# A change to a kernel

A Trainium2 kernel in raw Bass. Each change is traced through the code before it is run; then its result is given, and at the end why.

## The inputs

From the reference program:

~~~python
kernel_name = 'mk_metaformer_d2_conv_nhwc256_r4_02ba76'
~~~

The reference program's inputs, by name, type and shape:

~~~text
x: float32 [16, 16, 8, 64]
L0_conv_in_w: float32 [64, 192]
L0_conv_in_b: float32 [192]
L0_conv_out_w: float32 [64, 64]
L0_conv_out_b: float32 [64]
L0_conv_gamma: float32 [64]
L0_conv_beta: float32 [64]
L0_ffn_gate_w: float32 [64, 16]
L0_ffn_gate_b: float32 [16]
L0_ffn_w1: float32 [16, 64, 128]
L0_ffn_w2: float32 [16, 64, 128]
L0_ffn_w3: float32 [16, 128, 64]
L1_conv_in_w: float32 [64, 192]
L1_conv_in_b: float32 [192]
L1_conv_out_w: float32 [64, 64]
L1_conv_out_b: float32 [64]
L1_conv_gamma: float32 [64]
L1_conv_beta: float32 [64]
L1_ffn_Wg: float32 [64, 8]
L1_ffn_bg: float32 [8]
L1_ffn_W1: float32 [8, 64, 256]
L1_ffn_b1: float32 [8, 256]
L1_ffn_W2: float32 [8, 256, 64]
L1_ffn_b2: float32 [8, 64]
~~~

## The kernel

This version passes the check below. Parts that the changes do not touch are left out, as marked.

~~~python
import concourse.bass as bass
from concourse import mybir
from contextlib import ExitStack
H, W, B, D = 16, 16, 8, 64
P = 128
GB = 2
GROUPS = B // GB
LAYERS = 2
UNITS = LAYERS * GROUPS
TOK = GB * H * W
HALF = H * W // P
TILES = GB * HALF
SEQ = 16
NSEQ = TOK // SEQ
PAD = SEQ + 1
SCAN = NSEQ * PAD + 1
EXPERTS = (16, 8)
STEPS = EXPERTS
PAIRS = tuple(e // 2 for e in EXPERTS)
# ... lines 20 to 24 left out
def layer(u):
    return u // GROUPS
def steps_before(u):
    return sum(STEPS[layer(v)] for v in range(u))
def pairs_before(u):
    return steps_before(u) // 2
def adds_before(u):
# ... lines 32 to 39 stand in the diff
    l, e = pair // PAIRS[0], 2 * (pair % PAIRS[0])
    return next(c for c, (layer_, first, end) in enumerate(UP_CHUNKS) if layer_ == l and first <= e < end)
def schedule():
    slots = [(-1, j) for j in range(BEFORE)] + [(u, j) for u in range(UNITS) for j in range(SLOTS)]
    plan, me_before, me_last = {}, {}, None
    a = [0] * UNITS
    b, e, x = list(a), list(a), list(a)
    def first(done, stages):
        return next((v for v in range(UNITS) if done[v] < stages), UNITS)
    for u, j in slots:
        here = []
        a_was, b_was, e_was, x_was = list(a), list(b), list(e), list(x)
        for v in range(UNITS):
            if a[v] == A_STAGES or (v and not a[v] and a_was[v - 1] < A_PERIOD):
# ... lines 54 to 60 stand in the diff
            here.append(("B", v, b[v]))
            b[v] += 1
        v, w = first(e, E_STAGES), first(x, X_STAGES)
        x_open = w == u - 1 and j >= X_FROM
        e_open = v < UNITS and v <= u + 1 and b_was[v] == B_STAGES
# ... lines 66 to 69 left out
        if x_goes:
            if not x[w]:
                me_before["X", w], me_last = me_last, ("X", w)
            here.append(("X", w, x[w]))
            x[w] += 1
        elif e_open:
            for _ in range(E_STAGES - e[v] if j == SLOTS - 1 and v == u + 1 else 1):
                if not e[v]:
                    me_before["E", v], me_last = me_last, ("E", v)
                here.append(("E", v, e[v]))
                e[v] += 1
        if (u, j) == (-1, BEFORE - 1):
            while e[0] < E_STAGES:
                if not e[0]:
# ... lines 84 to 90 stand in the diff
    assert first(a, A_STAGES) == first(b, B_STAGES) == first(e, E_STAGES) == UNITS and first(x, X_STAGES) == UNITS - 1
    return ([plan[-1, j] for j in range(BEFORE)], [[plan[u, j] for j in range(SLOTS)] for u in range(UNITS)],
            me_before)
def metaformer(nc, x, L0_conv_in_w, L0_conv_in_b, L0_conv_out_w, L0_conv_out_b, L0_conv_gamma, L0_conv_beta,
# ... lines 95 to 100 left out
    ACT = mybir.ActivationFunctionType
    conv_in_w, conv_in_b = (L0_conv_in_w, L1_conv_in_w), (L0_conv_in_b, L1_conv_in_b)
# ... lines 103 to 110 stand in the diff
        def sb(name, shape, dt=fp32):
            return ctx.enter_context(nc.sbuf_tensor(name, shape, dt))
        def sem(name):
            return ctx.enter_context(nc.semaphore(name))
# ... lines 115 to 122 stand in the diff
        in_lo = sb("in_lo", [P, LAYERS, 3, P], fp32r)
        out_raw = sb("out_raw", [P, LAYERS, D])
        out_scaled = sb("out_scaled", [P, LAYERS, D])
        out_hi = sb("out_hi", [P, LAYERS, D], fp32r)
        out_lo = sb("out_lo", [P, LAYERS, D], fp32r)
        gate_raw = sb("gate_raw", [P, LAYERS, 16])
        gate_hi = sb("gate_hi", [P, LAYERS, 16], fp32r)
        gate_lo = sb("gate_lo", [P, LAYERS, 16], fp32r)
        vectors = sb("vectors", [LAYERS, 6 * D + 16])
        wide = sb("wide", [LAYERS, 7, P])
        columns = sb("columns", [P, 7, LAYERS])
        half_bias = sb("half_bias", [P, 3, LAYERS])
        expert_rows = sb("expert_rows", [20, P])
        expert_bias = sb("expert_bias", [P, 20])
        out_bias = sb("out_bias", [D, LAYERS])
# ... lines 138 to 142 left out
        down0 = sb("down0", [P, 16, D])
        down1 = sb("down1", [P, 8, 2, D])
        stats = {n: sb(f"stats_{n}", [P, TILES, 6]) for n in "abe"}
# ... lines 146 to 152 stand in the diff
        tanh_f = sb("tanh_f", [P, TOK])
        tanh_i = sb("tanh_i", [P, TOK])
# ... lines 155 to 157 left out
        lam_h = sb("lam_h", [P, SCAN])
        add_w = sb("add_w", [P, SCAN])
# ... lines 160 to 166 stand in the diff
        logits_t = sb("logits_t", [16, TOK])
        logits = sb("logits", [P, TILES, 16])
        best = sb("best", [P, TILES, 8])
        best_at = sb("best_at", [P, TILES, 8], u32)
        best_atf = sb("best_atf", [P, TILES, 2])
        margin = sb("margin", [P, TILES])
        tanh_m = sb("tanh_m", [P, TILES])
        shares = sb("shares", [P, TILES, 2])
        pick = sb("pick", [P, 2, TILES, 16])
        gates = sb("gates", [P, TILES, 16])
# ... lines 177 to 184 left out
        DOWN = ctx.enter_context(nc.psum_tensor("DOWN", [P, TOK], fp32))
        MA, MB, ME = (ctx.enter_context(nc.psum_tensor(n, [P, TOK], fp32)) for n in ("MA", "MB", "ME"))
# ... lines 187 to 190 left out
        def tiles(t):
            return t.rearrange("p (t n) -> p t n", t=TILES)
        def body(t):
            return t[:, 0:NSEQ * PAD].rearrange("p (s n) -> p s n", n=PAD)[:, :, 1:PAD]
        def by_image(ap):
            return ap.rearrange("p (i s) n -> p i s n", i=GB)
        def turned(ap):
            return ap.rearrange("p (i s) n -> p i n s", i=GB)
        def square(t):
            return t.rearrange("p (i s n) -> p i s n", i=GB, s=H)
        s_x = [sem("rows_loaded_first"), sem("rows_loaded_others")]
        s_small = [sem(f"conv_weights_loaded{l}") for l in range(LAYERS)]
        s_up = [sem(f"up_loaded{c}") for c in range(len(UP_CHUNKS))]
        s_down = [sem(f"down_loaded{l}") for l in range(LAYERS)]
        s_vectors = sem("vectors_loaded")
        s_expert_rows = sem("expert_rows_loaded")
        s_zeroed = sem("vector_rows_zeroed")
        s_const = sem("constants_ready")
# ... lines 209 to 217 left out
        s_columns = sem("columns_ready")
        s_dve = sem("vector_chain")
# ... lines 220 to 226 stand in the diff
        s_proj = sem("projections_done")
        s_tanh_f = sem("tanh_f_ready")
# ... lines 229 to 243 left out
        s_conv = sem("conv_residual_done")
        s_lg = sem("logits_product")
# ... lines 246 to 252 stand in the diff
        s_gatec = sem("gates_copied")
        s_gsent = [sem(f"gates_sent{k}") for k in range(2)]
# ... lines 255 to 264 left out
        s_exit = sem("exit_residual_done")
        s_out = sem("rows_stored")
        N0 = steps_before(GROUPS)
# ... lines 268 to 272 left out
        def each_slot(u):
            per = SLOTS // STEPS[layer(u)]
# ... lines 275 to 290 stand in the diff
                for k in range(2):
                    part = slice(k * D, (k + 1) * D)
                    if l == 0:
                        for n, w in enumerate((L0_ffn_w1, L0_ffn_w2)):
                            sp.dma_start(up_raw[part, e, n, :], w[e, :, :].rearrange("e d h -> d e h")).then_inc(s_up[c], 16)
# ... lines 296 to 305 stand in the diff
            sp.dma_start(expert_rows[16:20, :], L1_ffn_b2.rearrange("(q k) o -> q (k o)", k=2)).then_inc(s_expert_rows, 16)
            def load_up1():
                sp.wait_ge(s_split, PAIRS[0])
                load_up(2)
            def broadcast_gates(u):
                sp.wait_ge(s_gatec, u + 1)
                e = EXPERTS[layer(u)]
                sp.dma_start(gates_dram[u, 0:e, :], gates_t[0:e, :]).then_inc(s_gsent[u % 2], 16)
                sp.wait_ge(s_gsent[u % 2], 16 * (u // 2 + 1))
                if u >= 2:
                    sp.wait_ge(s_pm, pairs_before(u - 1))
                by_pair = gates_dram[u, 0:e, :].rearrange("(q k) n -> k q n", k=2)
                for k in range(2):
                    sp.dma_start(gates_b[k * D:(k + 1) * D, u % 2, 0:e // 2, :],
                                 by_pair[k:k + 1, :, :].broadcast_to([D, e // 2, TOK])).then_inc(s_gback[u % 2], 16)
# ... lines 321 to 328 stand in the diff
                    load_up1()
                if u >= GROUPS + 2:
# ... lines 331 to 337 stand in the diff
            def link(ins):
                chain[0] += 1
                ins.then_inc(s_pool, 1)
                pool.wait_ge(s_pool, chain[0])
            nc.gpsimd.memset(vectors[:, :], 0.0).then_inc(s_zeroed, 1)
# ... lines 343 to 349 stand in the diff
                last = nc.gpsimd.memset(t[:, 0:SCAN:PAD], 0.0)
            last.then_inc(s_pads, 1)
# ... lines 352 to 362 stand in the diff
                pool.wait_ge(s_hi, pair + 1)
                wait_up(pool, pair)
                nc.gpsimd.tensor_tensor(lo[:, e, :, :], up_raw[:, e, :, :], hi[:, e, :, :].bitcast(fp32),
                                        ALU.subtract).then_inc(s_split, 1)
# ... lines 367 to 390 stand in the diff
                    return
                pool.wait_ge(s_pm, q + 1)
# ... lines 393 to 395 left out
                nc.gpsimd.tensor_tensor(t, t, weighted[:, q % 2, :], ALU.add).then_inc(s_sum, 1)
            def stages(slot):
                for part, u, k in slot:
                    if part == "A":
                        scans(u, k)
                    elif part == "B":
                        conv(u, k)
                    elif part == "E":
# ... lines 404 to 413 left out
            for u in range(UNITS):
                for i, slot in each_slot(u):
                    if i % 2 == 0:
                        if i >= 4:
                            add_pair(u, i // 2 - 2)
                        elif u:
                            add_pair(u - 1, PAIRS[layer(u - 1)] + i // 2 - 2)
# ... lines 421 to 423 left out
                        pair += 1
            for i in (-2, -1):
# ... lines 426 to 473 stand in the diff
                        act.wait_ge(s_lam, 2 * u)
                    else:
# ... lines 476 to 489 stand in the diff
                        act.wait_ge(s_gated, u)
                    else:
                        act.wait_ge(s_pads, 1)
                    nc.scalar.activation(by_image(body(lam_w)), square(tanh_f[:, :]), ACT.Copy, bias=0.5,
                                         scale=0.5).then_inc(s_lam, 1)
# ... lines 495 to 501 stand in the diff
                    nc.scalar.activation(turned(body(add_h)), by_image(body(add_w)), ACT.Copy).then_inc(s_add_h, 1)
                    nc.scalar.activation(turned(body(lam_h)), square(tanh_f[:, :]), ACT.Copy, bias=0.5,
                                         scale=0.5).then_inc(s_lam, 1)
# ... lines 505 to 517 stand in the diff
                    else:
                        act.wait_ge(s_outb_ready, LAYERS)
                    nc.scalar.activation(conv_y[:, :], MB[0:D, :], ACT.Identity,
                                         bias=out_bias[:, l:l + 1]).then_inc(s_yc, 1)
# ... lines 522 to 546 stand in the diff
                    nc.scalar.activation(gates_t[0:e, :], ME[0:e, :], ACT.Copy).then_inc(s_gatec, 1)
            def step(u, i):
# ... lines 549 to 551 left out
                if layer(u) == 0:
# ... lines 553 to 555 left out
                else:
# ... lines 557 to 559 left out
                    nc.scalar.activation(hidden[:, n % 4, 0, :], UP[:, a, :], ACT.Gelu,
                                         bias=expert_bias[:, 2 * i:2 * i + 1])
                    act.wait_ge(s_upb, n + 1)
                    nc.scalar.activation(hidden[:, n % 4, 1, :], UP[:, a + 1, :], ACT.Gelu,
                                         bias=expert_bias[:, 2 * i + 1:2 * i + 2]).then_inc(s_hid1, 1)
            def stages(slot):
                for part, u, k in slot:
                    if part == "A":
                        scans(u, k)
                    elif part == "B":
                        conv(u, k)
                    elif part == "E":
# ... lines 572 to 589 left out
        def _(dve):
            chain = [0]
            def link(ins):
                chain[0] += 1
                ins.then_inc(s_dve, 1)
                dve.wait_ge(s_dve, chain[0])
            def make_columns():
                dve.wait_ge(s_vectors, 16 * 5 * LAYERS)
                dve.wait_ge(s_zeroed, 2)
# ... lines 599 to 605 left out
                nc.vector.tensor_copy(wide[:, GATE_B, 0:16], vectors[:, 6 * D:6 * D + 16]).then_inc(s_wide, 1)
                dve.wait_ge(s_vturn, 1)
                turned_vectors = DOWN[:, 0:7 * LAYERS].rearrange("p (w l) -> p w l", l=LAYERS)
                nc.vector.tensor_copy(columns[:, :, :], turned_vectors)
                nc.vector.tensor_scalar(half_bias[:, :, :], turned_vectors[:, 0:3, :], 0.5, None,
                                        ALU.mult).then_inc(s_columns, 1)
            def conv_weights(l):
                dve.wait_ge(s_small[l], 16 * 6)
                dve.wait_ge(s_columns, 1)
                fog = in_wide
                for e in range(2):
                    nc.vector.tensor_copy(fog[:, FORGET, e:P:2], in_raw[:, l, 2 * D:3 * D])
                    nc.vector.tensor_copy(fog[:, OUTPUT, e:P:2], in_raw[:, l, D:2 * D])
                    d = e
                    nc.vector.tensor_copy(
                        fog[:, INPUT, :].rearrange("p (h d e) -> p h d e", d=2, e=2)[:, :, d, :],
                        in_raw[:, l, 0:D].rearrange("p (h e) -> p h e", e=2))
                link(nc.vector.tensor_scalar(out_scaled[:, l, :], out_raw[:, l, :], column(l, GAMMA), -1.0,
                                             ALU.mult, ALU.mult))
                e = EXPERTS[l]
                nc.vector.tensor_copy(in_hi[:, l, :, :], fog[:, :, :])
                nc.vector.tensor_copy(out_hi[:, l, :], out_scaled[:, l, :])
                link(nc.vector.tensor_copy(gate_hi[:, l, 0:e], gate_raw[:, l, 0:e]))
                nc.vector.tensor_tensor(in_lo[:, l, :, :], fog[:, :, :], in_hi[:, l, :, :].bitcast(fp32), ALU.subtract)
                nc.vector.tensor_tensor(out_lo[:, l, :], out_scaled[:, l, :], out_hi[:, l, :].bitcast(fp32), ALU.subtract)
                nc.vector.tensor_tensor(gate_lo[:, l, 0:e], gate_raw[:, l, 0:e], gate_hi[:, l, 0:e].bitcast(fp32),
                                        ALU.subtract).then_inc(s_conv_w, 1)
            def biases_ready():
                dve.wait_ge(s_outb, 1)
                dve.wait_ge(s_columns, 1)
                for l in range(LAYERS):
                    nc.vector.tensor_tensor(out_bias[:, l:l + 1], DOWN[0:D, l:l + 1], column(l, OUT_B, D),
# ... lines 638 to 653 stand in the diff
                nc.vector.tensor_tensor(parts[n][:, :, 1, :], norm[n][:, :, :], parts[n][:, :, 0, :],
                                        ALU.subtract).then_inc(s_parts[n], 1)
# ... lines 656 to 668 stand in the diff
                    if u:
                        dve.wait_ge(s_add_h, u)
                        dve.wait_ge(s_scan_w, u)
                    else:
                        dve.wait_ge(s_pads, 1)
# ... lines 674 to 680 stand in the diff
                        dve.wait_ge(s_sum_w, u)
                    nc.vector.tensor_tensor_scan(fwd_w[:, 0:SCAN - 1], lam_w[:, 0:SCAN - 1], add_w[:, 0:SCAN - 1],
# ... lines 683 to 689 stand in the diff
                        dve.wait_ge(s_sum_h, u)
                    nc.vector.tensor_tensor_scan(fwd_h[:, 0:SCAN - 1], lam_h[:, 0:SCAN - 1], add_h[:, 0:SCAN - 1],
# ... lines 692 to 718 stand in the diff
                e = EXPERTS[l]
# ... lines 720 to 732 stand in the diff
                    link(last)
                    nc.vector.tensor_tensor(margin[:, :], best[:, :, 0], best[:, :, 1], ALU.subtract).then_inc(s_margin, 1)
                    for t in range(TILES):
# ... lines 736 to 767 stand in the diff
                n = steps_before(u) + i
                dve.wait_ge(s_silu_h, n + 1)
# ... lines 770 to 772 left out
                nc.vector.tensor_tensor(hidden[:, n % 4, 0, :], silu_h[:, n % 2, :], UP[:, 2 * (n % 2) + 1, :],
                                        ALU.mult).then_inc(s_hid0, 1)
            def weigh_pair(u, i):
# ... lines 776 to 778 left out
                if i == 0:
# ... lines 780 to 782 left out
                    dst = total[:, u % 2, :]
                else:
                    dst = weighted[:, q % 2, :]
# ... lines 786 to 789 left out
                if layer(u) == 0:
                    nc.vector.tensor_tensor(dst, DOWN[:, :], g, ALU.mult).then_inc(s_pm, 1)
                else:
                    nc.vector.scalar_tensor_tensor(dst, DOWN[:, :], expert_bias[:, 16 + i:17 + i], g,
                                                   ALU.add, ALU.mult).then_inc(s_pm, 1)
            def stages(slot):
                for part, u, k in slot:
                    if part == "A":
                        scans(u, k)
                    elif part == "B":
                        conv(u, k)
                    elif part == "E":
                        entry(u, k)
                    else:
                        leave(u, k)
            for j, slot in enumerate(before):
# ... lines 806 to 811 stand in the diff
                elif j == BEFORE - 2:
                    conv_weights(1)
            for u in range(UNITS):
                for i, slot in each_slot(u):
                    if i % 2 == 0:
                        if i >= 4:
                            weigh_pair(u, i // 2 - 2)
                        elif u:
                            weigh_pair(u - 1, PAIRS[layer(u - 1)] + i // 2 - 2)
# ... lines 821 to 826 left out
        def _(pe):
            def product(dst, hi, lo, z):
                nc.tensor.matmul(dst, hi, z, start=True, stop=False)
                return nc.tensor.matmul(dst, lo, z, start=False, stop=True)
            def turn(dst, src, k=P):
                return nc.tensor.transpose(dst, src, ident[0:k, 0:k])
            def turn_vectors():
                pe.wait_ge(s_wide, 1)
                for which in range(7):
                    last = turn(DOWN[:, which * LAYERS:(which + 1) * LAYERS], wide[:, which, :], LAYERS)
                last.then_inc(s_vturn, 1)
            def small_products():
                pe.wait_ge(s_columns, 1)
                pe.wait_ge(s_expert_rows, 32)
                for l in range(LAYERS):
                    pe.wait_ge(s_small[l], 16 * 6)
                    nc.tensor.matmul(DOWN[0:D, l:l + 1], out_raw[0:D, l, :], column(l, BETA, D), start=True, stop=True)
                turn(DOWN[:, 32:52], expert_rows[:, :], 20).then_inc(s_outb, 1)
            def turn_parts(n, u, dst):
                pe.wait_ge(s_parts[n], u + 1)
                for t in range(TILES):
                    last = turn(dst[:, t * P:(t + 1) * P], parts[n][:, t, :, :].rearrange("p k d -> p (k d)"))
                last.then_inc(s_turn[n], 1)
            def wait_me(part, u):
                if me_before[part, u]:
                    was, v = me_before[part, u]
# ... lines 853 to 871 stand in the diff
                l = layer(u)
                if k == 0:
# ... lines 874 to 889 stand in the diff
                    last.then_inc(s_yturn, 1)
# ... lines 891 to 908 stand in the diff
                    last.then_inc(s_gateturn, 1)
            def leave(u, k):
                if k == 0:
                    pe.wait_ge(s_sum, adds_before(u + 1))
                    wait_me("X", u)
                    for t in range(TILES):
                        last = turn(ME[:, t * P:(t + 1) * P], total[:, u % 2, t * P:(t + 1) * P])
                    last.then_inc(s_xturn, 1)
            def up(u, i):
# ... lines 918 to 923 left out
                if i % 2 == 0 and u in (0, GROUPS):
                    pe.wait_ge(s_split, 8 * layer(u) + i // 2 + 1)
                hi, lo = (up_hi1, up_lo1) if layer(u) else (up_hi0, up_lo0)
# ... lines 927 to 929 left out
            def down(u, i):
# ... lines 931 to 936 left out
                if i == 0 and u in (0, GROUPS):
                    pe.wait_ge(s_down[layer(u)], 16)
                chunks = 1 + layer(u)
                for j in range(chunks):
                    for k in range(2):
                        w = down1[:, 2 * i + k, j, :] if layer(u) else down0[:, 2 * i + k, :]
                        last = nc.tensor.matmul(DOWN[k * D:(k + 1) * D, :], w, hidden[:, (2 * q + k) % 4, j, :],
                                                start=(j == 0), stop=(j == chunks - 1))
                last.then_inc(s_dn, 1)
# ... lines 946 to 955 left out
            pe.wait_ge(s_const, 1)
# ... lines 957 to 977 left out
def kernel(**inputs):
# ... lines 979 to 984 left out
    for name in _INS:
        a = _np.ascontiguousarray(inputs[name])
        arrays[f"in_{name}_dram"] = a
        args.append(nc.dram_tensor(f"in_{name}_dram", a.shape, _mybir.dt.from_np(a.dtype), kind="ExternalInput").ap())
    args.append(nc.dram_tensor("out_dram", (H, W, B, D), _mybir.dt.float32, kind="ExternalOutput").ap())
# ... lines 990 to 992 left out
~~~

## The check

Each version is built for the chip and then run in the instruction-level simulator with its race detector on. The run must end, and the outputs must be finite and agree with the reference within bounds. A version can fail by a data race, a semaphore race, a deadlock, NaN or inf, wrong values, a read of memory that it has not written, or a refusal by the build. The simulator fills memory that was never written with NaN and refuses most reads of bytes that still belong to an earlier tile.

## Change 1, to the kernel above

~~~diff
--- before.py
+++ after.py
@@ -32,8 +32,8 @@
     return pairs_before(u) - u
 UP_CHUNKS = ((0, 0, 4), (0, 4, 16), (1, 0, 8))
 SLOTS = 16
-A_STAGES, B_STAGES, E_STAGES, X_STAGES = 12, 9, 11, 2
-A_PERIOD = 8
+A_STAGES, B_STAGES, E_STAGES, X_STAGES = 11, 6, 10, 2
+A_PERIOD = 6
 BEFORE = A_STAGES + B_STAGES + 5
 X_FROM = 8
 def chunk(pair):
@@ -54,7 +54,7 @@
                 continue
             if v >= GROUPS and x_was[v - GROUPS] < X_STAGES:
                 continue
-            here.append(("A", v, a[v]))
+            here.insert(0, ("A", v, a[v]))
             a[v] += 1
         v = first(b, B_STAGES)
         if v < UNITS and a_was[v] == A_STAGES:
@@ -84,7 +84,7 @@
                     me_before["E", 0], me_last = me_last, ("E", 0)
                 here.append(("E", 0, e[0]))
                 e[0] += 1
-        plan[u, j] = here
+        plan[u, j] = here[::-1]
         if j == SLOTS - 1 and u + 1 < UNITS and u >= 0:
             assert e[u + 1] == E_STAGES, (u, e)
     me_before["X", UNITS - 1] = me_last
@@ -103,8 +103,8 @@
     conv_out_w, conv_out_b = (L0_conv_out_w, L1_conv_out_w), (L0_conv_out_b, L1_conv_out_b)
     gamma, beta = (L0_conv_gamma, L1_conv_gamma), (L0_conv_beta, L1_conv_beta)
     gate_w, gate_b = (L0_ffn_gate_w, L1_ffn_Wg), (L0_ffn_gate_b, L1_ffn_bg)
-    x_rows = x.rearrange("h w (g i) d -> (h w) g i d", g=GROUPS)
-    out_rows = out.rearrange("h w (g i) d -> (h w) g i d", g=GROUPS)
+    x_rows = x.rearrange("(f h) w b d -> (h w) f (b d)", f=HALF)
+    out_rows = out.rearrange("(f h) w b d -> (h w) f (b d)", f=HALF)
     before, beside, me_before = schedule()
     ctx = ExitStack()
     with ctx:
@@ -115,8 +115,9 @@
         ident = sb("ident", [P, P])
         iota_i = sb("iota_i", [P, 16], i32)
         iota = sb("iota", [P, 16])
+        over_d = sb("over_d", [P, D])
         minus_half = sb("minus_half", [P, TILES])
-        rows = sb("rows", [P, GROUPS, GB, HALF, D])
+        rows = sb("rows", [P, HALF, GROUPS, GB, D])
         in_raw = sb("in_raw", [P, LAYERS, 3 * D])
         in_wide = sb("in_wide", [P, 3, P])
         in_hi = sb("in_hi", [P, LAYERS, 3, P], fp32r)
@@ -146,7 +147,6 @@
         moments = {n: sb(f"moments_{n}", [P, TILES, 2]) for n in "abe"}
         spread = {n: sb(f"spread_{n}", [P, TILES]) for n in "abe"}
         rstd = {n: sb(f"rstd_{n}", [P, TILES]) for n in "abe"}
-        shift = {n: sb(f"shift_{n}", [P, TILES]) for n in "abe"}
         norm = {n: sb(f"norm_{n}", [P, TILES, D]) for n in "abe"}
         parts = {n: sb(f"parts_{n}", [P, TILES, 2, D]) for n in "abe"}
         conv_z = sb("conv_z", [P, TOK], fp32r)
@@ -160,7 +160,6 @@
         add_h = sb("add_h", [P, SCAN])
         fwd_w, rev_w, fwd_h, rev_h = (sb(n, [P, SCAN]) for n in ("fwd_w", "rev_w", "fwd_h", "rev_h"))
         gated = sb("gated", [P, TOK])
-        heads = sb("heads", [P, TILES, D])
         heads_z = sb("heads_z", [P, TOK], fp32r)
         conv_y = sb("conv_y", [D, TOK])
         tok_z = sb("tok_z", [P, 2, TOK], fp32r)
@@ -220,7 +219,7 @@
         s_pool = sem("pool_chain")
         s_stats = {n: sem(f"moments_ready_{n}") for n in "abe"}
         s_rstd = {n: sem(f"rstd_ready_{n}") for n in "abe"}
-        s_norm = {n: sem(f"normalised_{n}") for n in "abe"}
+        s_centred = {n: sem(f"centred_{n}") for n in "abe"}
         s_parts = {n: sem(f"norm_parts_ready_{n}") for n in "abe"}
         s_turn = {n: sem(f"norm_turned_{n}") for n in "abe"}
         s_z = {n: sem(f"norm_columns_ready_{n}") for n in "abe"}
@@ -246,7 +245,7 @@
         s_lgc = sem("logits_copied")
         s_lgturn = sem("logits_turned")
         s_margin = sem("margin_ready")
-        s_lgread = sem("logits_read")
+        s_pick = sem("best_marked")
         s_tm = sem("margin_tanh")
         s_gates = sem("gates_ready")
         s_gateturn = sem("gates_turned")
@@ -275,16 +274,17 @@
             for i in range(STEPS[layer(u)]):
                 yield i, [s for j in range(per) for s in beside[u][per * i + j]]
         def group_rows(u):
-            return rows[:, u % GROUPS, :, :, :].rearrange("p i f d -> p (i f) d")
+            return rows[:, :, u % GROUPS, :, :].rearrange("p f i d -> p i f d")
+        def by_tile(t):
+            return t.rearrange("p (i f) d -> p i f d", i=GB)
         def wait_up(eng, pair):
             eng.wait_ge(s_up[chunk(pair)], 64 if pair < PAIRS[0] else 32)
         block = ctx.enter_context(nc.Block())
         @block.sync
         def _(sp):
             def load_rows(first, end, s):
-                for half in range(HALF):
-                    sp.dma_start(rows[:, first:end, :, half, :],
-                                 x_rows[half * P:(half + 1) * P, first:end, :, :]).then_inc(s, 16)
+                sp.dma_start(rows[:, :, first:end, :, :].rearrange("p f g i d -> p f (g i d)"),
+                             x_rows[:, :, first * GB * D:end * GB * D]).then_inc(s, 16)
             def load_up(c):
                 l, first, end = UP_CHUNKS[c]
                 e = slice(first, end)
@@ -296,10 +296,26 @@
                     else:
                         sp.dma_start(up_raw[part, e, :, :],
                                      L1_ffn_W1[e, :, :].rearrange("e d (j h) -> d e j h", j=2)).then_inc(s_up[c], 16)
+            def load_vectors(l):
+                at = 0
+                for src in (conv_in_b[l], gamma[l], beta[l], conv_out_b[l], gate_b[l]):
+                    n = src.shape[0]
+                    sp.dma_start(vectors[l:l + 1, at:at + n], src.rearrange("(a n) -> a n", a=1)).then_inc(s_vectors, 16)
+                    at += n
+            def load_conv(l):
+                for dst, src in ((in_raw[:, l, :], conv_in_w[l]), (out_raw[:, l, :], conv_out_w[l]),
+                                 (gate_raw[:, l, 0:EXPERTS[l]], gate_w[l])):
+                    for k in range(2):
+                        sp.dma_start(dst[k * D:(k + 1) * D, :], src).then_inc(s_small[l], 16)
             load_rows(0, 1, s_x[0])
+            sp.wait_ge(s_zeroed, 1)
+            load_vectors(0)
+            load_vectors(1)
+            load_conv(0)
+            load_rows(1, GROUPS, s_x[1])
             load_up(0)
-            load_rows(1, GROUPS, s_x[1])
             load_up(1)
+            load_conv(1)
             sp.dma_start(down0[:, :, :], L0_ffn_w3.rearrange("e h o -> h e o")).then_inc(s_down[0], 16)
             sp.dma_start(down1[:, :, :, :], L1_ffn_W2.rearrange("e (j h) o -> h e j o", j=2)).then_inc(s_down[1], 16)
             sp.dma_start(expert_rows[0:16, :], L1_ffn_b1.rearrange("e (j h) -> (e j) h", j=2)).then_inc(s_expert_rows, 16)
@@ -321,8 +337,8 @@
             def store_rows(u):
                 g = u % GROUPS
                 sp.wait_ge(s_exit, u + 1)
-                for half in range(HALF):
-                    sp.dma_start(out_rows[half * P:(half + 1) * P, g, :, :], rows[:, g, :, half, :]).then_inc(s_out, 16)
+                sp.dma_start(out_rows[:, :, g * GB * D:(g + 1) * GB * D],
+                             rows[:, :, g, :, :].rearrange("p f i d -> p f (i d)")).then_inc(s_out, 16)
             for u in range(UNITS):
                 broadcast_gates(u)
                 if u == 0:
@@ -331,7 +347,7 @@
                     store_rows(u - 2)
             for u in (UNITS - 2, UNITS - 1):
                 store_rows(u)
-            sp.wait_ge(s_out, 16 * HALF * GROUPS)
+            sp.wait_ge(s_out, 16 * GROUPS)
         @block.gpsimd
         def _(pool):
             chain = [0]
@@ -343,7 +359,12 @@
             link(nc.gpsimd.memset(ident[:, :], 0.0))
             nc.gpsimd.affine_select(out=ident[:, :], in_=ident[:, :], compare_op=ALU.not_equal, fill=1.0, base=0,
                                     pattern=[[-1, P]], channel_multiplier=1).then_inc(s_const, 1)
-            nc.gpsimd.iota(iota_i[:, :], [[1, 16]], base=0, channel_multiplier=0).then_inc(s_const, 1)
+            link(nc.gpsimd.iota(iota_i[:, :], [[1, 16]], base=0, channel_multiplier=0))
+            pool.wait_ge(s_const, 1)
+            by_channel = ident[:, :].rearrange("p (h d e) -> p h d e", d=2, e=2)
+            nc.gpsimd.tensor_tensor(over_d[:, :].rearrange("p (h e) -> p h e", e=2), by_channel[:, :, 0, :],
+                                    by_channel[:, :, 1, :], ALU.add).then_inc(s_const, 1)
+            nc.gpsimd.tensor_copy(iota[:, :], iota_i[:, :]).then_inc(s_const, 1)
             link(nc.gpsimd.memset(minus_half[:, :], -0.5))
             nc.gpsimd.memset(wide[:, GATE_B, :], 0.0).then_inc(s_zeroed, 1)
             for t in (lam_w, lam_h, add_w, add_h):
@@ -352,11 +373,9 @@
             def make_rstd(n, u, eps):
                 pool.wait_ge(s_stats[n], u + 1)
                 if u:
-                    pool.wait_ge(s_norm[n], u)
+                    pool.wait_ge(s_parts[n], u)
                 link(nc.gpsimd.tensor_scalar(spread[n][:, :], moments[n][:, :, 1], eps, None, ALU.add))
-                link(nc.gpsimd.tensor_tensor(rstd[n][:, :], spread[n][:, :], minus_half[:, :], ALU.pow))
-                link(nc.gpsimd.tensor_tensor(shift[n][:, :], moments[n][:, :, 0], rstd[n][:, :], ALU.mult))
-                nc.gpsimd.tensor_scalar(shift[n][:, :], shift[n][:, :], -1.0, None, ALU.mult).then_inc(s_rstd[n], 1)
+                nc.gpsimd.tensor_tensor(rstd[n][:, :], spread[n][:, :], minus_half[:, :], ALU.pow).then_inc(s_rstd[n], 1)
             def split_up(pair):
                 hi, lo = (up_hi0, up_lo0) if pair < 8 else (up_hi1, up_lo1)
                 e = slice(2 * pair % 16, 2 * pair % 16 + 2)
@@ -367,24 +386,36 @@
             def scans(u, k):
                 if k == 0:
                     make_rstd("a", u, EPS_C)
-                elif k == 9:
+                elif k == 8:
                     pool.wait_ge(s_scan_w, u + 1)
                     if u:
                         pool.wait_ge(s_gturn, u)
                     nc.gpsimd.tensor_tensor(square(gated[:, :]), by_image(body(fwd_w)), by_image(body(rev_w)),
                                             ALU.add).then_inc(s_sum_w, 1)
-                elif k == 10:
+                elif k == 9:
                     pool.wait_ge(s_scan_h, u + 1)
                     link(nc.gpsimd.tensor_tensor(body(fwd_h), body(fwd_h), body(rev_h), ALU.add))
                     pool.wait_ge(s_sum_w, u + 1)
                     nc.gpsimd.tensor_tensor(square(gated[:, :]), square(gated[:, :]), turned(body(fwd_h)),
                                             ALU.add).then_inc(s_sum_h, 1)
             def conv(u, k):
-                if k == 1:
+                if k == 0:
                     make_rstd("b", u, SCALE * SCALE * EPS_T)
             def entry(u, k):
+                e = EXPERTS[layer(u)]
                 if k == 0:
                     make_rstd("e", u, EPS_T)
+                elif k == 8:
+                    pool.wait_ge(s_tm, u + 1)
+                    nc.gpsimd.tensor_scalar(shares[:, :, 0], tanh_m[:, :], 0.5, 0.5, ALU.mult, ALU.add)
+                    link(nc.gpsimd.tensor_scalar(shares[:, :, 1], tanh_m[:, :], -0.5, 0.5, ALU.mult, ALU.add))
+                    pool.wait_ge(s_pick, u + 1)
+                    p, share = pick[:, :, :, 0:e], shares[:, :, :].rearrange("p t k -> p k t").unsqueeze(3)
+                    link(nc.gpsimd.tensor_tensor(p, p, share.broadcast_to([P, 2, TILES, e]), ALU.mult))
+                    if u:
+                        pool.wait_ge(s_gateturn, u)
+                    nc.gpsimd.tensor_tensor(gates[:, :, 0:e], pick[:, 0, :, 0:e], pick[:, 1, :, 0:e],
+                                            ALU.add).then_inc(s_gates, 1)
             def add_pair(u, i):
                 q = pairs_before(u) + i
                 if i == 0:
@@ -426,48 +457,19 @@
                 add_pair(UNITS - 1, PAIRS[1] + i)
         @block.scalar
         def _(act):
-            def load_conv(l):
-                s = s_small[l]
-                for k in range(2):
-                    act.dma_start(in_raw[k * D:(k + 1) * D, l, :], conv_in_w[l]).then_inc(s, 16)
-                for k in range(2):
-                    part = slice(k * D, (k + 1) * D)
-                    act.dma_start(out_raw[part, l, :], conv_out_w[l]).then_inc(s, 16)
-                    act.dma_start(gate_raw[part, l, 0:EXPERTS[l]], gate_w[l]).then_inc(s, 16)
-            def load_vectors(l):
-                at = 0
-                for src in (conv_in_b[l], gamma[l], beta[l], conv_out_b[l], gate_b[l]):
-                    n = src.shape[0]
-                    act.dma_start(vectors[l:l + 1, at:at + n], src.rearrange("(a n) -> a n", a=1)).then_inc(s_vectors, 16)
-                    at += n
-            act.wait_ge(s_zeroed, 1)
-            load_vectors(0)
-            load_vectors(1)
-            for l in range(LAYERS):
-                load_conv(l)
             def round_up(pair):
                 hi = up_hi0 if pair < 8 else up_hi1
                 e = slice(2 * pair % 16, 2 * pair % 16 + 2)
                 wait_up(act, pair)
                 nc.scalar.activation(hi[:, e, :, :], up_raw[:, e, :, :], ACT.Copy).then_inc(s_hi, 1)
-            def normalise(n, u, src):
-                act.wait_ge(s_rstd[n], u + 1)
-                if u:
-                    act.wait_ge(s_parts[n], u)
-                for t in range(TILES):
-                    last = nc.scalar.activation(norm[n][:, t, :], src[:, t, :], ACT.Identity,
-                                                bias=shift[n][:, t:t + 1], scale=rstd[n][:, t:t + 1])
-                last.then_inc(s_norm[n], 1)
             def scans(u, k):
                 l = layer(u)
-                if k == 2:
-                    normalise("a", u, group_rows(u))
-                elif k == 4:
+                if k == 3:
                     act.wait_ge(s_turn["a"], u + 1)
                     if u:
                         act.wait_ge(s_proj, 3 * u)
                     nc.scalar.activation(conv_z[:, :], MA[:, :], ACT.Copy).then_inc(s_z["a"], 1)
-                elif k == 5:
+                elif k == 4:
                     act.wait_ge(s_proj, 3 * u + 1)
                     if u:
                         act.wait_ge(s_add_w, u)
@@ -476,14 +478,14 @@
                         act.wait_ge(s_columns, 1)
                     nc.scalar.activation(tanh_f[:, :], MA[:, :], ACT.Tanh, bias=half_bias[:, F_B, l:l + 1],
                                          scale=0.5).then_inc(s_tanh_f, 1)
-                elif k == 6:
+                elif k == 5:
                     act.wait_ge(s_proj, 3 * u + 2)
                     if u:
                         act.wait_ge(s_add_w, u)
                     nc.scalar.activation(tanh_i[:, :], MA[:, :], ACT.Tanh, bias=half_bias[:, I_B, l:l + 1], scale=0.5)
                     nc.scalar.activation(value_i[:, :], MA[:, :], ACT.Identity,
                                          bias=column(l, I_B)).then_inc(s_value, 1)
-                elif k == 7:
+                elif k == 6:
                     act.wait_ge(s_tanh_f, u + 1)
                     if u:
                         act.wait_ge(s_scan_w, u)
@@ -495,7 +497,7 @@
                     act.wait_ge(s_proj, 3 * u + 3)
                     nc.scalar.activation(tanh_o[:, :], MA[:, :], ACT.Tanh, bias=half_bias[:, O_B, l:l + 1],
                                          scale=0.5).then_inc(s_tanh_o, 1)
-                elif k == 8:
+                elif k == 7:
                     act.wait_ge(s_add_w, u + 1)
                     if u:
                         act.wait_ge(s_scan_h, u)
@@ -505,13 +507,11 @@
             def conv(u, k):
                 l = layer(u)
                 if k == 3:
-                    normalise("b", u, heads)
-                elif k == 5:
                     act.wait_ge(s_turn["b"], u + 1)
                     if u:
                         act.wait_ge(s_y, u)
                     nc.scalar.activation(heads_z[:, :], MB[:, :], ACT.Copy).then_inc(s_z["b"], 1)
-                elif k == 6:
+                elif k == 4:
                     act.wait_ge(s_y, u + 1)
                     if u:
                         act.wait_ge(s_yturn, u)
@@ -522,25 +522,23 @@
             def entry(u, k):
                 l = layer(u)
                 e = EXPERTS[l]
-                if k == 2:
-                    normalise("e", u, group_rows(u))
-                elif k == 4:
+                if k == 3:
                     act.wait_ge(s_turn["e"], u + 1)
                     if u >= 2:
                         act.wait_ge(s_upb, steps_before(u - 1))
                     nc.scalar.activation(tok_z[:, u % 2, :], ME[:, :], ACT.Copy).then_inc(s_z["e"], 1)
-                elif k == 5:
+                elif k == 4:
                     act.wait_ge(s_lg, u + 1)
                     if u:
                         act.wait_ge(s_lgturn, u)
                     nc.scalar.activation(logits_t[0:e, :], ME[0:e, :], ACT.Identity,
                                          bias=column(l, GATE_B, e)).then_inc(s_lgc, 1)
-                elif k == 8:
+                elif k == 7:
                     act.wait_ge(s_margin, u + 1)
                     if u:
                         act.wait_ge(s_gates, u)
                     nc.scalar.activation(tanh_m[:, :], margin[:, :], ACT.Tanh, scale=0.5).then_inc(s_tm, 1)
-                elif k == 10:
+                elif k == 9:
                     act.wait_ge(s_gateturn, u + 1)
                     if u:
                         act.wait_ge(s_gsent[(u - 1) % 2], 16 * ((u - 1) // 2 + 1))
@@ -638,16 +636,23 @@
                                             ALU.add).then_inc(s_outb_ready, 1)
                 nc.vector.tensor_copy(expert_bias[:, :], DOWN[:, 32:52]).then_inc(s_expert_bias, 1)
             def make_moments(n, u, src):
+                tile = src if len(src.shape) == 4 else by_tile(src)
                 if u:
                     dve.wait_ge(s_rstd[n], u)
                 for t in range(TILES):
-                    last = nc.vector.bn_stats(stats[n][:, t, :], src[:, t, :])
+                    last = nc.vector.bn_stats(stats[n][:, t, :], tile[:, t // HALF, t % HALF, :])
                 link(last)
                 for t in range(TILES):
                     last = nc.vector.bn_aggr(moments[n][:, t, :], stats[n][:, t, :])
                 last.then_inc(s_stats[n], 1)
+                dve.wait_ge(s_stats[n], u + 1)
+                mean = moments[n][:, :, 0:1].broadcast_to([P, TILES, D])
+                nc.vector.tensor_tensor(by_tile(norm[n]), tile, by_tile(mean), ALU.subtract).then_inc(s_centred[n], 1)
             def make_parts(n, u):
-                dve.wait_ge(s_norm[n], u + 1)
+                dve.wait_ge(s_rstd[n], u + 1)
+                dve.wait_ge(s_centred[n], u + 1)
+                link(nc.vector.tensor_tensor(norm[n][:, :, :], norm[n][:, :, :],
+                                             rstd[n][:, :].unsqueeze(2).broadcast_to([P, TILES, D]), ALU.mult))
                 if u:
                     dve.wait_ge(s_turn[n], u)
                 link(nc.vector.tensor_copy(parts[n][:, :, 0, :].bitcast(fp32r), norm[n][:, :, :]))
@@ -656,13 +661,13 @@
             def scans(u, k):
                 if k == 0:
                     if u < GROUPS:
-                        dve.wait_ge(s_x[min(u, 1)], 16 * HALF)
+                        dve.wait_ge(s_x[min(u, 1)], 16)
                     else:
                         dve.wait_ge(s_exit, u - GROUPS + 1)
                     make_moments("a", u, group_rows(u))
-                elif k == 3:
+                elif k == 2:
                     make_parts("a", u)
-                elif k == 7:
+                elif k == 6:
                     dve.wait_ge(s_value, u + 1)
                     link(nc.vector.scalar_tensor_tensor(value_i[:, :], tanh_i[:, :], 1.0, value_i[:, :],
                                                         ALU.add, ALU.mult))
@@ -674,7 +679,7 @@
                     dve.wait_ge(s_tanh_f, u + 1)
                     nc.vector.scalar_tensor_tensor(by_image(body(add_w)), square(tanh_f[:, :]), 1.0,
                                                    square(value_i[:, :]), ALU.subtract, ALU.mult).then_inc(s_add_w, 1)
-                elif k == 8:
+                elif k == 7:
                     dve.wait_ge(s_add_w, u + 1)
                     dve.wait_ge(s_lam, 2 * u + 1)
                     if u:
@@ -683,7 +688,7 @@
                                                  0.0, ALU.mult, ALU.add)
                     nc.vector.tensor_tensor_scan(rev_w[:, SCAN - 1:0:-1], lam_w[:, SCAN - 1:0:-1],
                                                  add_w[:, SCAN - 1:0:-1], 0.0, ALU.mult, ALU.add).then_inc(s_scan_w, 1)
-                elif k == 9:
+                elif k == 8:
                     dve.wait_ge(s_add_h, u + 1)
                     dve.wait_ge(s_lam, 2 * u + 2)
                     if u:
@@ -692,27 +697,21 @@
                                                  0.0, ALU.mult, ALU.add)
                     nc.vector.tensor_tensor_scan(rev_h[:, SCAN - 1:0:-1], lam_h[:, SCAN - 1:0:-1],
                                                  add_h[:, SCAN - 1:0:-1], 0.0, ALU.mult, ALU.add).then_inc(s_scan_h, 1)
-                elif k == 11:
+                elif k == 10:
                     dve.wait_ge(s_sum_h, u + 1)
                     dve.wait_ge(s_tanh_o, u + 1)
                     nc.vector.scalar_tensor_tensor(gated[:, :], tanh_o[:, :], 1.0, gated[:, :],
                                                    ALU.add, ALU.mult).then_inc(s_gated, 1)
             def conv(u, k):
-                if k == 1:
+                if k == 0:
                     dve.wait_ge(s_gturn, u + 1)
-                    if u:
-                        dve.wait_ge(s_norm["b"], u)
-                    link(nc.vector.tensor_reduce(
-                        heads[:, :, :].rearrange("p t (h e) -> p (t h) e", e=2),
-                        MB[:, :].rearrange("p (t h d e) -> p (t h) e d", t=TILES, d=2, e=2),
-                        mybir.AxisListType.X, ALU.add))
-                    make_moments("b", u, heads)
-                elif k == 4:
+                    make_moments("b", u, MB[:, 0:TILES * D].rearrange("p (t d) -> p t d", t=TILES))
+                elif k == 2:
                     make_parts("b", u)
-                elif k == 8:
+                elif k == 5:
                     dve.wait_ge(s_yturn, u + 1)
                     r = group_rows(u)
-                    nc.vector.tensor_tensor(r, r, MB[:, 0:TILES * D].rearrange("p (t d) -> p t d", t=TILES),
+                    nc.vector.tensor_tensor(r, r, by_tile(MB[:, 0:TILES * D].rearrange("p (t d) -> p t d", t=TILES)),
                                             ALU.add).then_inc(s_conv, 1)
             def entry(u, k):
                 l = layer(u)
@@ -720,13 +719,10 @@
                 if k == 0:
                     dve.wait_ge(s_conv, u + 1)
                     make_moments("e", u, group_rows(u))
-                elif k == 3:
+                elif k == 2:
                     make_parts("e", u)
-                elif k == 7:
+                elif k == 6:
                     dve.wait_ge(s_lgturn, u + 1)
-                    if u == 0:
-                        dve.wait_ge(s_const, 2)
-                        nc.vector.tensor_copy(iota[:, :], iota_i[:, :])
                     link(nc.vector.tensor_copy(logits[:, :, 0:e], ME[:, 0:TILES * e].rearrange("p (t e) -> p t e", t=TILES)))
                     for t in range(TILES):
                         last = nc.vector.max(best[:, t, :], logits[:, t, 0:e])
@@ -736,32 +732,21 @@
                         last = nc.vector.max_index(best_at[:, t, :], best[:, t, :], logits[:, t, 0:e])
                     link(last)
                     link(nc.vector.tensor_copy(best_atf[:, :, :], best_at[:, :, 0:2]))
-                    for k2 in range(2):
-                        last = nc.vector.tensor_tensor(
-                            pick[:, k2, :, 0:e], iota[:, 0:e].unsqueeze(1).broadcast_to([P, TILES, e]),
-                            best_atf[:, :, k2:k2 + 1].broadcast_to([P, TILES, e]), ALU.is_equal)
-                    last.then_inc(s_lgread, 1)
-                elif k == 9:
-                    dve.wait_ge(s_tm, u + 1)
-                    nc.vector.tensor_scalar(shares[:, :, 0], tanh_m[:, :], 0.5, 0.5, ALU.mult, ALU.add)
-                    link(nc.vector.tensor_scalar(shares[:, :, 1], tanh_m[:, :], -0.5, 0.5, ALU.mult, ALU.add))
-                    dve.wait_ge(s_lgread, u + 1)
-                    for k2 in range(2):
-                        last = nc.vector.tensor_tensor(pick[:, k2, :, 0:e], pick[:, k2, :, 0:e],
-                                                       shares[:, :, k2:k2 + 1].broadcast_to([P, TILES, e]), ALU.mult)
-                    link(last)
-                    if u:
-                        dve.wait_ge(s_gateturn, u)
-                    nc.vector.tensor_tensor(gates[:, :, 0:e], pick[:, 0, :, 0:e], pick[:, 1, :, 0:e],
-                                            ALU.add).then_inc(s_gates, 1)
+                    if u:
+                        dve.wait_ge(s_gates, u)
+                    else:
+                        dve.wait_ge(s_const, 3)
+                    places = iota[:, 0:e].unsqueeze(1).unsqueeze(1).broadcast_to([P, 2, TILES, e])
+                    at = best_atf[:, :, :].rearrange("p t k -> p k t").unsqueeze(3).broadcast_to([P, 2, TILES, e])
+                    nc.vector.tensor_tensor(pick[:, :, :, 0:e], places, at, ALU.is_equal).then_inc(s_pick, 1)
             def leave(u, k):
                 if k == 1:
                     dve.wait_ge(s_xturn, u + 1)
                     dve.wait_ge(s_conv, u + 1)
                     r = group_rows(u)
                     m = tiles(ME[:, :])
-                    link(nc.vector.tensor_tensor(r, r, m[:, :, 0:D], ALU.add))
-                    nc.vector.tensor_tensor(r, r, m[:, :, D:P], ALU.add).then_inc(s_exit, 1)
+                    link(nc.vector.tensor_tensor(r, r, by_tile(m[:, :, 0:D]), ALU.add))
+                    nc.vector.tensor_tensor(r, r, by_tile(m[:, :, D:P]), ALU.add).then_inc(s_exit, 1)
             def step(u, i):
                 if layer(u):
                     return
@@ -806,6 +791,7 @@
                 stages(slot)
                 if j == 2:
                     make_columns()
+                elif j == 3:
                     conv_weights(0)
                 elif j == A_STAGES:
                     biases_ready()
@@ -853,19 +839,19 @@
                     pe.wait_ge(s_gatec if was == "E" else s_exit, v + 1)
             def scans(u, k):
                 l = layer(u)
-                if k == 4:
+                if k == 3:
                     if u:
                         pe.wait_ge(s_tanh_o, u)
                     turn_parts("a", u, MA)
-                elif k == 5:
+                elif k == 4:
                     pe.wait_ge(s_z["a"], u + 1)
                     if u in (0, GROUPS):
                         pe.wait_ge(s_conv_w, l + 1)
                     product(MA[:, :], in_hi[:, l, FORGET, :], in_lo[:, l, FORGET, :], conv_z[:, :]).then_inc(s_proj, 1)
-                elif k == 6:
+                elif k == 5:
                     pe.wait_ge(s_tanh_f, u + 1)
                     product(MA[:, :], in_hi[:, l, INPUT, :], in_lo[:, l, INPUT, :], conv_z[:, :]).then_inc(s_proj, 1)
-                elif k == 7:
+                elif k == 6:
                     pe.wait_ge(s_value, u + 1)
                     product(MA[:, :], in_hi[:, l, OUTPUT, :], in_lo[:, l, OUTPUT, :], conv_z[:, :]).then_inc(s_proj, 1)
             def conv(u, k):
@@ -874,16 +860,19 @@
                     pe.wait_ge(s_gated, u + 1)
                     if u:
                         pe.wait_ge(s_conv, u)
+                    else:
+                        pe.wait_ge(s_const, 2)
                     for t in range(TILES):
-                        last = turn(MB[:, t * P:(t + 1) * P], gated[:, t * P:(t + 1) * P])
+                        last = nc.tensor.matmul(MB[:, t * D:(t + 1) * D], gated[:, t * P:(t + 1) * P], over_d[:, :],
+                                                start=True, stop=True)
                     last.then_inc(s_gturn, 1)
-                elif k == 5:
-                    pe.wait_ge(s_stats["b"], u + 1)
+                elif k == 3:
+                    pe.wait_ge(s_centred["b"], u + 1)
                     turn_parts("b", u, MB)
-                elif k == 6:
+                elif k == 4:
                     pe.wait_ge(s_z["b"], u + 1)
                     product(MB[0:D, :], out_hi[:, l, :], out_lo[:, l, :], heads_z[:, :]).then_inc(s_y, 1)
-                elif k == 7:
+                elif k == 5:
                     pe.wait_ge(s_yc, u + 1)
                     for t in range(TILES):
                         last = turn(MB[:, t * D:(t + 1) * D], conv_y[:, t * P:(t + 1) * P], D)
@@ -891,18 +880,18 @@
             def entry(u, k):
                 l = layer(u)
                 e = EXPERTS[l]
-                if k == 4:
+                if k == 3:
                     wait_me("E", u)
                     turn_parts("e", u, ME)
-                elif k == 5:
+                elif k == 4:
                     pe.wait_ge(s_z["e"], u + 1)
                     product(ME[0:e, :], gate_hi[:, l, 0:e], gate_lo[:, l, 0:e], tok_z[:, u % 2, :]).then_inc(s_lg, 1)
-                elif k == 6:
+                elif k == 5:
                     pe.wait_ge(s_lgc, u + 1)
                     for t in range(TILES):
                         last = turn(ME[:, t * e:(t + 1) * e], logits_t[0:e, t * P:(t + 1) * P], e)
                     last.then_inc(s_lgturn, 1)
-                elif k == 10:
+                elif k == 9:
                     pe.wait_ge(s_gates, u + 1)
                     for t in range(TILES):
                         last = turn(ME[0:e, t * P:(t + 1) * P], gates[:, t, 0:e])
~~~

### Trace

1. The diff, hunk by hunk.
- Stage counts become 11, 6, 10, 2, and A_PERIOD 6.
- `schedule()`: A entries go in with `insert(0, ...)`, and `plan[u, j] = here[::-1]`.
- `x_rows`, `out_rows` and `rows` change layout; `over_d` [128, 64] is new; `shift` and `heads` go.
- `s_norm` becomes `s_centred`, and `s_lgread` becomes `s_pick`.
- `group_rows` is now 4-D and `by_tile` is new. Row loads and stores are one DMA each. The weight and vector DMAs move from the ACT queue to SP.
- Pool: `over_d` and `iota` are made, `s_const` reaches 3, `make_rstd` is shorter, and entry k=8 forms the gates.
- ACT: the normalise stages go, and the others are renumbered.
- DVE: centring and scaling are added, heads come straight from `MB`, and `pick` is one instruction.
- PE: conv k=0 uses `matmul` with `over_d`; the stages are renumbered.

2. Row layout. `x_rows` is (h w) f (b d) with f=2, h=8, w=16: 128 partitions, 2 halves, 512 elements. Group g takes columns g*128 to g*128+127, which match (i d) of `rows[:, f, g, i, d]`. Tile t reads `[t // 2, t % 2]`, that is i, f, the former order. `s_x` gets 16 per load and DVE waits for 16; `s_out` gets 16 over the 4 stores for each of the two layers' final units, and the final wait is 16*4 = 64. `store_rows` starts at u=6 with unit 4, giving units 4 to 7, so 64 is the full count. This closes.

3. Constants. Does the wait `s_const` 2 cover `over_d`? Pool increments at `affine_select` (1), waits for it, then at the `over_d` add (2), then at the `iota` copy (3). PE waits for 2 before the first conv k=0, and DVE waits for 3 before its first `iota` read. `iota_i` is linked before its copy. `over_d` sums channels (h, d=0, e) and (h, d=1, e), which is the old reduce over d. The product is [128 tokens, 64], four of them in 256 columns of one bank. Each has `start=True`; the Trainium skill's page on PSUM says this clears bits and not data, and nothing accumulates across t, so the neighbours survive.

4. `MB` ownership. DVE reads `MB` in bn_stats and in the subtract after `s_gturn`; the subtract increments `s_centred["b"]`, and PE waits for it before `turn_parts("b", u, MB)`. The subtract has one PSUM input and one SBUF input, which is legal. Closed.

5. `norm`, `rstd` and `moments`. Pool overwrites `rstd` for u after `s_parts[n]` >= u, whose increment follows DVE's multiply. DVE overwrites `moments` after `s_rstd` >= u, and centring waits on `s_stats` u+1. The multiply waits on `s_rstd` and `s_centred` and is linked before the copy into `parts`. Closed.

6. Gates. DVE writes `pick` after `s_gates` >= u, Pool multiplies after `s_pick` u+1, and `gates` is written after `s_gateturn` >= u. `shares` is linked before use. No gap appears here.

7. The schedule order. With u=-1, slots 0 to 10 run A of unit 0 (k=0..10). B needs `a_was[0] == 11`, so it takes slots 11 to 16. E needs `b_was[0] == 6`, so it starts no earlier than slot 17. BEFORE = 11 + 6 + 5 = 22, so the last slot is 21. The burst case `j == SLOTS - 1` is slot 15, where E is not open. E therefore has k=0 at 17, 1 at 18, 2 at 19, 3 at 20 and 4 at 21. Lines 66 to 69 are left out; they could only delay E, since the append sites are printed.

8. In slot 21, `while e[0] < E_STAGES` then appends k=5, 6, 7, 8, 9. `here` is [A entries with the newest first, E4, E5, E6, E7, E8, E9]. Question: does the reversal undo only the A insertions? `here[::-1]` gives E9, E8, E7, E6, E5, E4 and then the A entries in ascending unit order. The A order is restored, but the run of E stages is descending. Before the change `plan[u, j] = here` left the E run ascending.

9. Does a consumer sort them again? `schedule` returns `plan[-1, j]` unchanged. DVE runs `for j, slot in enumerate(before)` with `stages(slot)`, and `stages` walks `for part, u, k in slot` in list order. The `before` loops of PE, ACT and Pool are left out and were not altered; the printed headers of `stages` on Pool and ACT have the same form.

10. Waits in slot 21 for u=0, in queue order.
- PE first meets k=9: `pe.wait_ge(s_gates, 1)`. Its k=5, which increments `s_lgturn`, sits behind that.
- Pool meets k=8: `pool.wait_ge(s_tm, 1)`, before it can increment `s_gates`.
- ACT meets k=9 first: `act.wait_ge(s_gateturn, 1)`. Its k=7, the only increment of `s_tm`, sits behind that.
- DVE meets k=6: `dve.wait_ge(s_lgturn, 1)`, before `s_margin`.

The cycle is ACT k=9 on `s_gateturn` from PE k=9, on `s_gates` from Pool k=8, on `s_tm` from ACT k=7, which is behind ACT k=9. All these semaphores are 0 for unit 0, so no earlier increment can satisfy a wait.

11. Can an engine skip ahead? A wait stands in the engine's own instruction stream, and the Trainium skill's overview gives each engine its own stream and program counter. PE's reorder window pulls weight loads ahead of matmuls, not past a semaphore wait in the stream. The cycle holds on every timing. Later burst slots at j=15 would reverse in the same way.

12. Remaining places. SP waits on `s_zeroed` 1, which Pool's first memset gives with nothing before it. The counts for `s_vectors` (5 per layer) and `s_small` (6 per layer) stay. Neither blocks anything.

13. Weighing. The data and semaphore orderings traced all close. The reversed E run in slot 21 stops ACT, PE, Pool and DVE before the first expert step on every schedule. The forecast is a hang with no output produced.

Verdict before the run: it deadlocks (chance of passing: 4 in 100).

### Result

The version deadlocked.

~~~text
DeadlockException: Deadlock detected!
simulate(): machine quiescent with 45 timeline(s) still parked — deadlock:
  core 0 I-1501: parked on SemWait { wait: SyncWait { sync_type: semaphore, id: 163, ant_name: Some("logits_turned"), wait_mode: sem_ge_imm, wait_value: Some(1), wait_reg: None }, receive_overhead_ns: 7 }
  core 0 I-242: parked on SemWait { wait: SyncWait { sync_type: semaphore, id: 166, ant_name: Some("margin_tanh"), wait_mode: sem_ge_imm, wait_value: Some(1), wait_reg: None }, receive_overhead_ns: 35 }
[cut]
~~~

## Trying a fix

Steps 8 and 10 found this: `here[::-1]` reverses the E run, so DVE's E6 parks on `logits_turned` and Pool's E8 on `margin_tanh`, both at 1; the message is cut after these. The order E/X, B, A must survive with stages ascending.

~~~diff
--- before.py
+++ after.py
@@ -85,5 +85,5 @@
                 here.append(("E", 0, e[0]))
                 e[0] += 1
-        plan[u, j] = here[::-1]
+        plan[u, j] = sorted(here, key=lambda s: ("EXBA".index(s[0]), s[1], s[2]))
         if j == SLOTS - 1 and u + 1 < UNITS and u >= 0:
             assert e[u + 1] == E_STAGES, (u, e)
~~~

Slot 21 now gives E4 to E9 ascending, and the same key covers the bursts at slot 15. Parts keep the changed order, E or X, then B, then A by unit, so only the faulty run moves. Cross-unit waits of A and B look back, to earlier units: A units are at least 6 stages apart and B needs a finished A. The remaining risk is a race or a wait in left-out lines that the deadlock hid. Chance of passing: 85 in 100.

The patched version passed the check.

The run confirms that with each part's stages ascending by unit the check no longer deadlocks; the patched version was not run on a chip. The patch cures the fault and gives up nothing of the change: E or X, then B, then A by unit, with the A entries still put in by `insert`, whose effect the sort now makes moot. The fear of a race or wait in left-out lines did not come true in this check.

## Why change 1 failed

The rule comes from the code: an engine runs a slot's stages in list order, so a stage that waits holds back every stage after it, and no wait may depend, directly or through other engines, on a stage held back behind it. Before the change `plan[u, j] = here` kept the appended E run ascending. The Trainium skill's overview gives each engine its own stream, synchronised only by semaphores, so a chip would hang too (not run).

The trace in hindsight. The forecast was right. Step 8 is false in one detail: its list for slot 21 leaves out a B entry. A of unit 1 runs in slots 6 to 16, so B of unit 1 starts in slot 17 and its k=4 falls in slot 21, appended between the A entries and E4. Reversed, it comes after E4 and before the A entries, so the E run still comes first and the cycle is unchanged. Step 11, and the fix after it, speak of bursts at slot 15. By the printed lines a later unit's E run starts in slot 0 or 1 at one stage a slot, with at most two slots given to X, and so is complete before slot 15. Unless the left-out lines delay it, slot 21 is the only slot that the reversal harms. Step 2 words the stores loosely: the four stores are of units 4 to 7, all of the second layer, 16 each, and its total of 64 is right. Steps 8 and 10 decided it. The result fits the reading in steps 7 and 9 of the left-out lines, the `x_goes` lines and the `before` loops of PE, ACT and Pool, since the two printed waits are for 1, those of unit 0; the message does not show the PE and ACT waits. The other hunks (steps 2 to 6) stand in the patched version, whose pass agrees with them in the simulator only.

To carry over. When a change reverses or sorts a per-slot list of pipeline stages, write out the slot that holds several stages of one unit, here the catch-up burst, and check on every engine that no wait needs, even through other engines, a stage that now stands behind it.
